# Moving index staging from GpSimd to VectorE and most of the variance-plus-eps step to ScalarE

A Trainium2 kernel in raw Bass, reviewed for correctness before it was run.

## The reference

~~~python
import numpy as np
import jax
import jax.numpy as jnp
def _softmax(x, axis=-1):
    return jax.nn.softmax(x, axis=axis)
def _gelu(x):
    return jax.nn.gelu(x, approximate=True)
def _silu(x):
    return jax.nn.silu(x)
def _sigmoid(x):
    return jax.nn.sigmoid(x)
def _layernorm(x, axis=-1, eps=1e-05):
    m = jnp.mean(x, axis=axis, keepdims=True)
    v = jnp.var(x, axis=axis, keepdims=True)
    return (x - m) / jnp.sqrt(v + eps)
def _scatter_add(tgt, idx, src, axis=0):
    return tgt.at[idx].add(src)
def _segment_sum(src, seg, n):
    return jax.ops.segment_sum(src, seg, n)
kernel_name = 'mk_gnn_resnorm_d1_gnn_r64_60270e'
def setup_inputs(seed: int=0):
    np.random.seed(seed)
    _w = jnp.asarray
    def _rec_inputs():
        import jax
        import jax.numpy as jnp
        _gk = jax.random.key(seed)
        x = -0.000202 + 1 * jax.random.normal(jax.random.fold_in(_gk, 1), (50000, 128), jnp.float32)
        src = jax.random.randint(jax.random.fold_in(_gk, 2), (12500,), 0, 50000, jnp.int32)
        dst = jnp.minimum((50000 * jax.random.uniform(jax.random.fold_in(_gk, 3), (12500,)) ** 2.0).astype(jnp.int32), 49999)
        _o = jnp.argsort(dst, stable=True)
        src = src[_o]
        dst = dst[_o]
        edge_attr_128 = -5.16925e-05 + 1.00005 * jax.random.normal(jax.random.fold_in(_gk, 11), (12500, 128), jnp.float32)
        return (x, src, dst, edge_attr_128)
    x, src, dst, edge_attr_128 = _rec_inputs()
    def _L0_gnn_setup():
        import jax, jax.numpy as jnp
        import numpy as np
        N_NODES = 50000
        N_EDGES = 12500
        X_DIM = 128
        HID = 128
        IN_CH = X_DIM + HID
        OUT_CH = 128
        key = jax.random.key(seed)
        ks = jax.random.split(key, 10)
        x = jax.random.normal(ks[0], (N_NODES, X_DIM), dtype=jnp.float32)
        edge_index = jax.random.randint(ks[1], (2, N_EDGES), 0, N_NODES, dtype=jnp.int64)
        edge_attr = jax.random.normal(ks[2], (N_EDGES, HID), dtype=jnp.float32)
        def lin(k, fan_in, fan_out):
            k1, k2 = jax.random.split(k)
            bound = 1.0 / np.sqrt(fan_in)
            W = jax.random.uniform(k1, (fan_in, fan_out), minval=-bound, maxval=bound, dtype=jnp.float32)
            b = jax.random.uniform(k2, (fan_out,), minval=-bound, maxval=bound, dtype=jnp.float32)
            return (W, b)
        W0, b0 = lin(ks[3], IN_CH, HID)
        W2, b2 = lin(ks[4], HID, HID)
        W3, b3 = lin(ks[5], HID, OUT_CH)
        return {'x': x, 'edge_index': edge_index, 'edge_attr': edge_attr, 'W0': W0, 'b0': b0, 'W2': W2, 'b2': b2, 'W3': W3, 'b3': b3}
    _L0_gnn_all = _L0_gnn_setup()
    _L0_gnn_in = {k: v for k, v in _L0_gnn_all.items() if k in ('W0', 'b0', 'W2', 'b2', 'W3', 'b3')}
    del _L0_gnn_all
    return {'x': x, 'src': src, 'dst': dst, 'edge_attr_128': edge_attr_128, 'L0_gnn_W0': _L0_gnn_in['W0'], 'L0_gnn_b0': _L0_gnn_in['b0'], 'L0_gnn_W2': _L0_gnn_in['W2'], 'L0_gnn_b2': _L0_gnn_in['b2'], 'L0_gnn_W3': _L0_gnn_in['W3'], 'L0_gnn_b3': _L0_gnn_in['b3']}
def reference(x, src, dst, edge_attr_128, L0_gnn_W0, L0_gnn_b0, L0_gnn_W2, L0_gnn_b2, L0_gnn_W3, L0_gnn_b3):
    import jax
    import jax.numpy as jnp
    def _L0_gnn_ref(x, edge_index, edge_attr, W0, b0, W2, b2, W3, b3):
        import jax, jax.numpy as jnp
        import numpy as np
        N_NODES = 50000
        N_EDGES = 12500
        X_DIM = 128
        HID = 128
        IN_CH = X_DIM + HID
        OUT_CH = 128
        edge_sum = jax.ops.segment_sum(edge_attr, edge_index[0], num_segments=x.shape[0])
        inputs = jnp.concatenate([x, edge_sum], axis=1)
        h = jax.nn.elu(inputs @ W0 + b0)
        h = jax.nn.elu(h @ W2 + b2)
        out = h @ W3 + b3
        return out
    edge_index = jnp.stack([src, dst])
    x = _layernorm(x + _L0_gnn_ref(x, edge_index, edge_attr_128, L0_gnn_W0, L0_gnn_b0, L0_gnn_W2, L0_gnn_b2, L0_gnn_W3, L0_gnn_b3), axis=-1)
    return x
_drawn_inputs = setup_inputs
def setup_inputs(seed=0):
    import zlib
    import numpy as np
    out = dict(_drawn_inputs(seed))
    spreads = {}
    factors = {'L0_gnn_b0': 5.114}
    for name, (base, spread) in spreads.items():
        noise = np.random.default_rng([zlib.crc32(name.encode()), seed]).standard_normal(out[name].shape)
        drawn = base * np.exp(spread * noise) if base else spread * noise
        out[name] = jnp.asarray(drawn.astype(out[name].dtype))
    for name, factor in factors.items():
        out[name] = (out[name] * factor).astype(out[name].dtype)
    return out
~~~

## The kernel before

This version passed the check below.

Parts that the change does not touch are left out, as marked.

~~~python
from contextlib import ExitStack
import concourse.bass as bass
from concourse import mybir
ALU = mybir.AluOpType
ACT = mybir.ActivationFunctionType
AX_X = mybir.AxisListType.X
F32 = mybir.dt.float32
BF16 = mybir.dt.bfloat16
I32 = mybir.dt.int32
P = 128
J = 4
EP = 125
DIG = 256
UNIT = 5
NPAY = 4
EPS = 1e-5
ROUND = 12582912.0
SKIP = 65536.0
def gnn_resnorm(nc, x, src, attr, W0, b0, W2, b2, W3, b3, key_rows, x_rows, out):
    N, F = x.shape
    E = src.shape[0]
    assert F == P and E % (EP * J) == 0 and N < DIG * DIG and N < SKIP
    EC = E // EP
    ROWS = J * P
    COLS = J * EP
    ND = -(-N // ROWS)
    NE = EC // J
    NI = ND + NE
    SLOTS = 4
    PASS = EC // UNIT
    LAG = 4
    STEPS = PASS + LAG
    FRONT = LAG * UNIT
    SC = FRONT + EC + FRONT
    HEAD = 4
    AT_PASS = (HEAD, HEAD + STEPS)
    AT_KEYS = HEAD + 2 * STEPS
    AT_SUMS = AT_KEYS + 4
    AT_GATHER = AT_SUMS + NE - 1
    AHEAD = 2
    LOOP_GATHER = (ND - 1 - AHEAD - AT_GATHER) // 4
    MID = AT_GATHER + 4 * LOOP_GATHER
    GATHER_END = AT_GATHER + NE - 1
    AT_EDGES = -(-(ND + 5) // 4) * 4
    LOOP_EDGES = (NI - AHEAD - AT_EDGES) // 4
    STEPS_END = NI + 5
    HALF = 16
    BLOCK = P // HALF
    BLOCKS = -(-EC // BLOCK)
    assert STEPS % 4 == 0 and (NE - 1) % 4 == 0 and EC % UNIT == 0 and HALF * HALF == DIG
    assert MID <= GATHER_END <= AT_EDGES and GATHER_END - NE + 1 + AHEAD < ND
    with ExitStack() as ctx:
        def sb(name, shape, dt=F32):
            return ctx.enter_context(nc.sbuf_tensor(name, shape, dt))
        def psum(name):
            return ctx.enter_context(nc.psum_tensor(name, [P, J * P], F32))
        def sem(name):
            return ctx.enter_context(nc.semaphore(name))
        xT_ps = psum("xT_ps")
        l1_ps = psum("l1_ps")
        l2_ps = psum("l2_ps")
        z_ps = [psum(f"z_ps{k}") for k in range(2)]
        rank_ps = [psum(f"rank_ps{k}") for k in range(2)]
# ... lines 64 to 71 left out
        w3_mean = sb("w3_mean", [P, 1])
        minus_one = sb("minus_one", [P, 1])
        bias_x = sb("bias_x", [P, 1])
        bias1 = sb("bias1", [P, 1])
        neg_bias1 = sb("neg_bias1", [P, 1])
        bias2 = sb("bias2", [P, 1])
        neg_bias2 = sb("neg_bias2", [P, 1])
        bias_rest = sb("bias_rest", [P, 2])
        bias_low = sb("bias_low", [P, 2], BF16)
        bias_parts = sb("bias_parts", [P, 2, 3])
        bias_rows = sb("bias_rows", [P, 2, P], BF16)
        ones_row = sb("ones_row", [P, J * P], BF16)
        neg_half = sb("neg_half", [P, J])
        diff_i = sb("diff_i", [P, P], I32)
        diff = sb("diff", [P, P])
        count_i = sb("count_i", [P, DIG], I32)
        count = sb("count", [P, DIG], BF16)
        prow_i = sb("prow_i", [P, 1], I32)
        ident = sb("ident", [P, P])
# ... lines 91 to 98 left out
        with ExitStack() as sorting:
            def sb_sort(name, shape, dt=F32):
                return sorting.enter_context(nc.sbuf_tensor(name, shape, dt))
# ... lines 102 to 166 left out
        dve_chain = sem("dve_chain")
        pool_waits = sem("pool_waits")
        sp_waits = sem("sp_waits")
        setup_mm = sem("setup_mm")
# ... lines 171 to 193 left out
        keyB_loaded = sem("keyB_loaded")
        index_ready = sem("index_ready")
        attr_idx_ready = sem("attr_idx_ready")
        attr_loaded = [sem(f"attr_loaded{k}") for k in range(SLOTS)]
        same_ready = sem("same_ready")
        same_free = sem("same_free")
# ... lines 200 to 202 left out
        last_w_ready = sem("last_w_ready")
        carry_ready = sem("carry_ready")
        x_loaded = [sem(f"x_loaded{k}") for k in range(SLOTS)]
        x_gathered = [sem(f"x_gathered{k}") for k in range(2)]
        x_stashed = [sem(f"x_stashed{k}") for k in range(2)]
        x_idx_ready = sem("x_idx_ready")
        out_idx_ready = sem("out_idx_ready")
        xT_ps_ready = sem("xT_ps_ready")
        xT_ready = sem("xT_ready")
        l1_ready = sem("l1_ready")
        exp1_ready = sem("exp1_ready")
        min1_ready = sem("min1_ready")
        h1_ready = sem("h1_ready")
        l2_ready = sem("l2_ready")
        exp2_ready = sem("exp2_ready")
        min2_ready = sem("min2_ready")
        h2_ready = sem("h2_ready")
        z_ready = sem("z_ready")
        ssq_ready = sem("ssq_ready")
        var_ready = sem("var_ready")
        rstd_ready = sem("rstd_ready")
        o_ready = sem("o_ready")
        stored = [sem(f"stored{k}") for k in range(SLOTS)]
        scattered = [sem(f"scattered{k}") for k in range(SLOTS)]
        DENSE_ON = [len(range(k, ND, SLOTS)) for k in range(SLOTS)]
        def at_least(eng, semaphore, const, reg=0):
            if isinstance(reg, int):
                if const + reg > 0:
                    eng.wait_ge(semaphore, const + reg)
            else:
                assert const >= 0, const
                eng.wait_ge(semaphore, reg + const)
        def carried_at_least(eng, carrier, semaphore, const, reg=0):
            at_least(eng, semaphore, const, reg)
            if not isinstance(reg, int):
                eng.sem_inc(carrier, 1)
        def cut(ap, const, reg, size):
            if isinstance(reg, int):
                return ap[:, const + reg:const + reg + size]
            return ap[:, bass.ds(reg + const, size)]
        def times(reg, k):
            return reg * k
        def on_pe(s):
            return AT_PASS[0] <= s < AT_KEYS
        def is_edge(c):
            return c >= ND
        def item_in(c):
            return 0 <= c < NI
        def cols(c):
            return COLS if is_edge(c) else ROWS
        def rows(c):
            return slice(0, EP if is_edge(c) else P)
        def none(*_):
            return []
        def walk(eng, step, hist=none, sort_batch=none, finish=none, first=none, before_sums=none, sums=none, middle=none,
                 gather=none, after_gather=none, last=none):
            for c in range(HEAD):
                step(c, 0, 0, hist(c))
# ... lines 261 to 292 left out
            for c in range(AT_EDGES + 4 * LOOP_EDGES, STEPS_END):
                step(c, 0, 0, [])
        def run(parts, beside):
            beside = list(beside)
            for part in parts:
# ... lines 298 to 304 left out
        def _(sp):
# ... lines 306 to 323 left out
            def stash(e, r):
                carried_at_least(sp, sp_waits, x_gathered[e % 2], 64 * (e // 2 + 1), times(r, 32))
                sp.dma_start(x_rows_of(e, r), xg_sb[0:EP, e % 2, :]).then_inc(x_stashed[e % 2], 16)
            def load(c, m4, m):
                k = c % SLOTS
                if not item_in(c):
                    return
                carried_at_least(sp, sp_waits, xT_ps_ready, c - SLOTS + 1, m4)
                if not is_edge(c):
                    sp.dma_start(x_sb[:, k, :], rows_of(x, c, m)).then_inc(x_loaded[k], 16)
                else:
                    e = c - ND
                    carried_at_least(sp, sp_waits, x_stashed[e % 2], 16 * (e // 2 + 1), times(m, 32))
                    sp.dma_start(x_sb[0:EP, k, :], x_rows_of(e, m4)).then_inc(x_loaded[k], 16)
            def step(c, m4, m, beside):
                load(c + AHEAD, m4, m)
                i = c - 4
                if 0 <= i < ND:
                    carried_at_least(sp, sp_waits, o_ready, i + 1, m4)
                    if i == ND - 1:
                        sp.wait_ge(stored[(i - 1) % SLOTS], 16 * DENSE_ON[(i - 1) % SLOTS])
                    sp.dma_start(rows_of(out, i, m), o_sb[:, i % SLOTS, :]).then_inc(stored[i % SLOTS], 16)
                for part in beside:
                    part()
# ... lines 348 to 355 left out
            for k in range(SLOTS):
                sp.wait_ge(stored[k], 16 * DENSE_ON[k])
        @block.gpsimd
        def _(pool):
            nc.gpsimd.iota(diff_i[:], pattern=[[1, P]], base=0, channel_multiplier=-1).then_inc(consts_made, 1)
            nc.gpsimd.iota(count_i[:], pattern=[[1, DIG]], base=0, channel_multiplier=0).then_inc(consts_made, 1)
            nc.gpsimd.iota(prow_i[:], pattern=[[0, 1]], base=0, channel_multiplier=1).then_inc(consts_made, 1)
            for table in (onehot, row_hot, col_hot, col_pay, nibble_hot):
                nc.gpsimd.memset(table[:], 0.0).then_inc(tables_cleared, 1)
            pool.wait_ge(biases_ready, 1)
            def sort_batch(n, t, r):
                def one(u):
                    def do():
                        d = n * STEPS * UNIT + UNIT * t + u
                        if u == 0:
                            carried_at_least(pool, pool_waits, pay_pool, d + UNIT, times(r, UNIT))
                            nc.gpsimd.tensor_copy(pay_last[0:EP, :], cut(pay[0:EP, NPAY - 1, :], FRONT + UNIT * (t - 3),
                                                                         times(r, UNIT), UNIT)).then_inc(pay_last_ready, 1)
                            carried_at_least(pool, pool_waits, pay_last_ready, n * STEPS + t + 1, r)
                        carried_at_least(pool, pool_waits, col_ready, d + 1, times(r, UNIT))
                        carried_at_least(pool, pool_waits, place_free, d + UNIT + 1, times(r, UNIT))
                        nc.gpsimd.tensor_scalar(col_pay[0:EP, UNIT * ((t - 3) % 2) + u, NPAY - 1, :],
                                                col_hot[0:EP, UNIT * ((t - 3) % 4) + u, :],
                                                pay_last[0:EP, u:u + 1], None, ALU.mult).then_inc(pay_pool, 1)
                    return do
                return [one(u) for u in range(UNIT)]
            def gather_attr(g, r):
                gp = g % SLOTS
                at_least(pool, attr_loaded[gp], 64 * (g // SLOTS), times(r, 64 // SLOTS))
                carried_at_least(pool, pool_waits, same_free, 2 * J + J * (g - SLOTS + 1), times(r, J))
                nc.gpsimd.tensor_copy(attr_idx[0:EP, gp, :], cut(edge_i[0:EP, :], J * g, times(r, J), J))\
                    .then_inc(attr_idx_ready, 1)
                carried_at_least(pool, pool_waits, attr_idx_ready, g + 1, r)
                for j in range(J):
                    nc.gpsimd.indirect_dma_start(
                        out=attr_sb[0:EP, gp, j, :], out_offset=None, in_=attr[:, :],
                        in_offset=bass.IndirectOffsetOnAxis(ap=attr_idx[0:EP, gp, j:j + 1], axis=0),
                    ).then_inc(attr_loaded[gp], 16)
            def gather_x(e, r):
                gp = e % 2
                at_least(pool, x_stashed[gp], 16 * (e // 2), times(r, 8))
                nc.gpsimd.tensor_copy(x_idx[0:EP, gp, :], cut(key_i[0:EP, :], J * e, times(r, J), J))\
                    .then_inc(x_idx_ready, 1)
                carried_at_least(pool, pool_waits, x_idx_ready, e + 1, r)
                for j in range(J):
                    nc.gpsimd.indirect_dma_start(
                        out=xg_sb[0:EP, gp, j * P:(j + 1) * P], out_offset=None, in_=x[:, :],
                        in_offset=bass.IndirectOffsetOnAxis(ap=x_idx[0:EP, gp, j:j + 1], axis=0),
                    ).then_inc(x_gathered[gp], 16)
            def scatter_out(c, m4, m):
                k = c % SLOTS
                e = c - ND
                at_least(pool, scattered[k], 64 * (e // SLOTS), times(m, 64))
                carried_at_least(pool, pool_waits, o_ready, c + 1, m4)
                nc.gpsimd.tensor_copy(out_idx[0:EP, k, :], cut(target_i[0:EP, :], e * J, times(m4, J), J))\
                    .then_inc(out_idx_ready, 1)
                carried_at_least(pool, pool_waits, out_idx_ready, e + 1, m4)
                for j in range(J):
                    nc.gpsimd.indirect_dma_start(
                        out=out[:, :], out_offset=bass.IndirectOffsetOnAxis(ap=out_idx[0:EP, k, j:j + 1], axis=0),
                        in_=o_sb[0:EP, k, j * P:(j + 1) * P], in_offset=None,
                        bounds_check=N - 1, oob_is_err=False,
                    ).then_inc(scattered[k], 16)
            def step(c, m4, m, beside):
                for part in beside:
                    part()
                if item_in(c - 5) and is_edge(c - 5):
                    scatter_out(c - 5, m4, m)
                if item_in(c - 3):
                    i = c - 3
                    q = rows(i)
                    carried_at_least(pool, pool_waits, ssq_ready, i + 1, m4)
                    nc.gpsimd.tensor_scalar(var_eps[q, i % 2, :], ssq[q, i % 2, :], EPS, None, ALU.add).then_inc(var_ready, 1)
                    at_least(pool, var_ready, i + 1, m4)
                    carried_at_least(pool, pool_waits, o_ready, i - 1, m4)
                    nc.gpsimd.tensor_tensor(rstd[q, i % 2, :], var_eps[q, i % 2, :], neg_half[q, :], ALU.pow)\
                        .then_inc(rstd_ready, 1)
            def finish(n):
                if n < 2:
                    pool.wait_ge(pay_ready, 2 * n + 1)
            def first():
                pool.wait_ge(index_ready, 1)
                gather_attr(0, 0)
                gather_attr(1, 0)
            def last():
                for k in range(SLOTS):
                    pool.wait_ge(stored[k], 16 * DENSE_ON[k])
            walk(pool, step, finish=finish, first=first, last=last,
                 sort_batch=sort_batch,
                 sums=lambda g, r: [lambda: gather_attr(g + 2, r)] if g + 2 < NE else [],
                 middle=lambda: gather_x(0, 0),
                 gather=lambda e, r: [lambda: gather_x(e + 1, r)])
            for k in range(SLOTS):
                pool.wait_ge(scattered[k], 64 * len([i for i in range(ND, NI) if i % SLOTS == k]))
        @block.tensor
        def _(pe):
            T = nc.tensor
            def small_products():
# ... lines 454 to 463 left out
                T.matmul(l2_ps[:, 0:1], center[:], b_in[:, 2:3], start=True, stop=False)
                T.matmul(l2_ps[:, 0:1], w3c[:], minus_one[:], start=False, stop=True).then_inc(setup_mm, 1)
                pe.wait_ge(b3_ready, 2)
                T.matmul(z_ps[0][:, 0:1], w0x[:], bias_x[:], start=True, stop=True).then_inc(setup_mm, 1)
# ... lines 468 to 521 left out
            def first():
# ... lines 523 to 526 left out
                T.transpose(perm_ps[0:EC, 0:EP], key[0:EP, 0:EC], ident[0:EP, 0:EP]).then_inc(key_mm, 1)
                pe.wait_ge(index_ready, 1)
            def sums(g, r):
                def one(j):
                    def do():
                        if j == 0:
                            at_least(pe, attr_loaded[g % SLOTS], 64 * (g // SLOTS + 1), times(r, 64 // SLOTS))
                            at_least(pe, sum_ready, g, r)
                        at_least(pe, same_ready, J * g + j + 1, times(r, J))
# ... lines 536 to 538 left out
                    return do
                return [one(j) for j in range(J)]
            def middle():
                for part in sums(NE - 1, 0):
                    part()
                pe.wait_ge(last_ready, 1)
                T.matmul(perm_ps[0:EC, 0:P], lastT[:], w0e[:], start=True, stop=True).then_inc(last_mm, 1)
            def add_bias(ps, k, n, done):
                T.matmul(ps, bias_rows[0:3, k, :], ones_row[0:3, 0:n], start=False, stop=True).then_inc(done, 1)
            def layer1(c, m4, m):
                n = cols(c)
                at_least(pe, xT_ready, c + 1, m4)
                at_least(pe, h1_ready, c, m4)
                ps = l1_ps[:, 0:n]
                if on_pe(c + 1):
                    T.matmul(ps, w0x[:], xT[:, c % SLOTS, 0:n], start=True, stop=False)
                    add_bias(ps, 0, n, l1_ready)
                    return
                if not is_edge(c):
                    T.matmul(ps, w0x[:], xT[:, c % SLOTS, 0:n], start=True, stop=True).then_inc(l1_ready, 1)
                    return
                e = c - ND
                T.matmul(ps, w0x[:], xT[:, c % SLOTS, 0:n], start=True, stop=False)
                T.matmul(ps, w0e[:], cut(sumT[:, :], e * COLS, times(m, 4 * COLS), COLS), start=False, stop=False)
                at_least(pe, carry_ready, e + 1, m4)
                T.matmul(ps, last_w[0:EC, :], carry[0:EC, c % 2, :], start=False, stop=True).then_inc(l1_ready, 1)
            def turn(c, m4, m):
                q = EP if is_edge(c) else P
                at_least(pe, x_loaded[c % SLOTS], 16 * (c // SLOTS + 1), times(m, 16))
                at_least(pe, xT_ready, c, m4)
                for j in range(J):
                    mm = T.transpose(xT_ps[:, j * q:(j + 1) * q], x_sb[0:q, c % SLOTS, j * P:(j + 1) * P],
                                     ident[0:q, 0:q])
                mm.then_inc(xT_ps_ready, 1)
            def layer2(c, m4):
                n = cols(c)
                at_least(pe, h1_ready, c + 1, m4)
                at_least(pe, h2_ready, c, m4)
                if on_pe(c + 2):
                    T.matmul(l2_ps[:, 0:n], w2[:], h1[:, c % 2, 0:n], start=True, stop=False)
                    add_bias(l2_ps[:, 0:n], 1, n, l2_ready)
                else:
                    T.matmul(l2_ps[:, 0:n], w2[:], h1[:, c % 2, 0:n], start=True, stop=True).then_inc(l2_ready, 1)
            def layer3(c, m4):
                q = EP if is_edge(c) else P
                at_least(pe, h2_ready, c + 1, m4)
                at_least(pe, o_ready, c - 1, m4)
# ... lines 586 to 590 left out
            def step(c, m4, m, beside):
                parts = []
                if item_in(c - 1):
                    parts.append(lambda: layer1(c - 1, m4, m))
                if item_in(c):
                    parts.append(lambda: turn(c, m4, m))
                if item_in(c - 2):
                    parts.append(lambda: layer2(c - 2, m4))
                if item_in(c - 3):
                    parts.append(lambda: layer3(c - 3, m4))
                run(parts, beside)
# ... lines 602 to 604 left out
        def _(act):
            A = nc.scalar
            def sort_batch(n, t, r):
                def one(u):
                    def do():
                        d = n * STEPS * UNIT + UNIT * t + u
# ... lines 611 to 619 left out
            def finish(n):
                if n < 2:
                    act.wait_ge(pay_ready, 2 * n + 1)
            def copy_sums(g, r):
                def do():
                    at_least(act, same_free, 2 * J + J * (g + 1), times(r, J))
                    A.copy(cut(sumT[:, :], COLS * g, times(r, COLS), COLS), rank_ps[g % 2][:, 0:COLS]).then_inc(sum_ready, 1)
                return [list] * J + [do]
            def turned(c, m4):
                n = cols(c)
                at_least(act, xT_ps_ready, c + 1, m4)
                at_least(act, z_ready, c - SLOTS + 1, m4)
                A.activation(xT[:, c % SLOTS, 0:n], xT_ps[:, 0:n], ACT.Identity, bias=bias_x[:, 0:1]).then_inc(xT_ready, 1)
            def exp(c, m4, ps, ready, bias, e, free, done):
                n = cols(c)
                at_least(act, ready, c + 1, m4)
                at_least(act, free, c - 1, m4)
                A.activation(e[:, c % 2, 0:n], ps[:, 0:n], ACT.Exp, bias=bias[:, 0:1]).then_inc(done, 1)
            def squares(c, m4):
                q = rows(c)
                at_least(act, z_ready, c + 1, m4)
                at_least(act, rstd_ready, c - 1, m4)
                at_least(act, ssq_ready, c, m4)
                for j in range(J):
                    t = A.activation(sq[q, j, :], z_ps[c % 2][q, j * P:(j + 1) * P], ACT.Square,
                                     scale=float(P) ** -0.5, accum_out=ssq[q, c % 2, j:j + 1])
                t.then_inc(ssq_ready, 1)
            def step(c, m4, m, beside):
                parts = []
                if item_in(c - 1):
                    parts.append(lambda: exp(c - 1, m4, l1_ps, l1_ready, minus_one if on_pe(c) else bias1, e1,
                                             h1_ready, exp1_ready))
                if item_in(c):
                    parts.append(lambda: turned(c, m4))
                if item_in(c - 2):
                    parts.append(lambda: exp(c - 2, m4, l2_ps, l2_ready, minus_one if on_pe(c) else bias2, e2,
                                             h2_ready, exp2_ready))
                if item_in(c - 3):
                    parts.append(lambda: squares(c - 3, m4))
                run(parts, beside)
            act.wait_ge(biases_ready, 1)
            walk(act, step, finish=finish, sort_batch=sort_batch, sums=copy_sums,
                 middle=lambda: copy_sums(NE - 1, 0)[-1]())
        @block.vector
        def _(dve):
            chain = [0]
            def link(ins):
# ... lines 667 to 669 left out
            V = nc.vector
            def constants():
                dve.wait_ge(consts_made, 3)
                V.memset(zeros[:], 0.0)
                V.memset(minus_one[:], -1.0)
                V.memset(neg_half[:], -0.5)
                V.memset(ones[:], 1.0)
                V.memset(pay[:], 0.0)
                V.memset(pos[:], 0.0)
                V.memset(ones_f[:], 1.0)
                V.memset(ones_row[:], 1.0)
                V.memset(zeros_b[:], 0.0)
                V.memset(key[:], -1.0)
# ... lines 683 to 688 left out
                V.tensor_scalar(ident[:], diff[:], 0.0, None, ALU.is_equal)
                V.tensor_scalar(center[:], diff[:], 0.0, -1.0 / P, ALU.is_equal, ALU.add)
                V.tensor_copy(pay[0:EP, 2, FRONT:FRONT + EC], prow_i[0:EP, 0:1].to_broadcast([EP, EC]))
                V.tensor_copy(pay[0:EP, 3, FRONT:FRONT + EC], count_i[0:EP, 0:EC])
# ... lines 693 to 699 left out
            def biases():
# ... lines 701 to 704 left out
                dve.wait_ge(setup_mm, 1)
                V.tensor_copy(bias_x[:], l2_ps[:, 0:1]).then_inc(b3_ready, 1)
                link(V.tensor_scalar(bias2[:], l1_ps[:, 0:1], b_in[:, 1:2], None, ALU.add))
                V.tensor_scalar(neg_bias2[:], bias2[:], -1.0, None, ALU.mult)
# ... lines 709 to 764 left out
            def sort_batch(n, t, r):
# ... lines 766 to 779 left out
                def quotient():
                    at_least(dve, rank_free, d0 + 2, reg)
                    V.tensor_scalar(cut(quot[0:EP, :], old, reg, UNIT), cut(pos[0:EP, :], old, reg, UNIT),
                                    1.0 / EP, -(EP // 2) / EP, ALU.mult, ALU.add).then_inc(place_known, 1)
                def column():
                    at_least(dve, place_known, k + 1, r3)
                    V.tensor_scalar(cut(pos_col[0:EP, :], old, reg, UNIT), cut(quot[0:EP, :], old, reg, UNIT),
                                    ROUND, ROUND, ALU.add, ALU.subtract).then_inc(place_known, 1)
                def row():
                    at_least(dve, place_known, k + 2, r3)
                    V.scalar_tensor_tensor(out=cut(pos_row[0:EP, :], old, reg, UNIT), in0=cut(pos_col[0:EP, :], old, reg, UNIT),
                                           scalar=-float(EP), in1=cut(pos[0:EP, :], old, reg, UNIT),
                                           op0=ALU.mult, op1=ALU.add).then_inc(place_known, 1)
                def hots(u):
                    if u == 0:
                        at_least(dve, place_known, k + 3, r3)
                    at_least(dve, place_free, d0 + u + 1, reg)
                    slot = UNIT * ((t - 2) % 4) + u
                    V.tensor_scalar(row_hot[0:EP, slot, :], count[0:EP, 0:EP], cut(pos_row[0:EP, :], old + u, reg, 1), None,
                                    ALU.is_equal)
                    V.tensor_scalar(col_hot[0:EP, slot, :], count[0:EP, 0:EC], cut(pos_col[0:EP, :], old + u, reg, 1), None,
                                    ALU.is_equal).then_inc(col_ready, 1)
                return [lambda: (extract(-1), digit(0), quotient(), digit(1), column()),
                        lambda: (extract(0), row(), digit(2), hots(0)),
                        lambda: (extract(1), hots(1)),
                        lambda: (extract(2), digit(3), hots(2)),
                        lambda: (extract(3), digit(4), hots(3), hots(4))]
            def finish(n):
                if n == 0:
                    starts()
                    dve.sem_inc(pay_ready, 1)
                else:
                    dve.wait_ge(permuted, n)
                    V.tensor_copy(pay[0:EP, :, FRONT:FRONT + EC], perm_ps[0:EP, 0:NPAY * EC].rearrange("p (k c) -> p k c", k=NPAY))\
                        .then_inc(pay_ready, 1)
                dve.wait_ge(pay_ready, 2 * n + 1)
                if n < 2:
                    dve.wait_ge(rank_ready, 2 + n * (STEPS * UNIT + 1))
                    V.memset(onehot[:], 0.0).then_inc(pay_ready, 1)
                    dve.wait_ge(pay_ready, 2 * n + 2)
            def first():
                V.scalar_tensor_tensor(out=edge_f[0:EP, :], in0=pay[0:EP, 2, FRONT:FRONT + EC], scalar=float(EC),
                                       in1=pay[0:EP, 3, FRONT:FRONT + EC], op0=ALU.mult, op1=ALU.add)
                V.scalar_tensor_tensor(out=key[0:EP, 0:EC], in0=pay[0:EP, 0, FRONT:FRONT + EC], scalar=float(DIG),
                                       in1=pay[0:EP, 1, FRONT:FRONT + EC], op0=ALU.mult, op1=ALU.add).then_inc(key_ready, 1)
                dve.wait_ge(key_ready, 1)
                V.tensor_copy(key_i[0:EP, :], key[0:EP, 0:EC])
                V.tensor_copy(edge_i[0:EP, :], edge_f[0:EP, :])
                dve.wait_ge(key_mm, 2)
                V.tensor_copy(keyT[0:EC, :], perm_ps[0:EC, 0:EP]).then_inc(keyT_ready, 1)
                link(V.tensor_tensor(dup[0:EP, :], key[0:EP, 0:EC], rank_ps[0][0:EP, 0:EC], ALU.is_equal))
                link(V.scalar_tensor_tensor(out=target[0:EP, :], in0=dup[0:EP, :], scalar=SKIP, in1=key[0:EP, 0:EC],
                                            op0=ALU.mult, op1=ALU.add))
                V.tensor_copy(target_i[0:EP, :], target[0:EP, :]).then_inc(index_ready, 1)
            def before_sums():
                dve.wait_ge(keyB_loaded, 16)
                for part in sums(-1, 0):
                    part()
            def sums(g, r):
                def one(j):
                    def do():
                        c = J * (g + 1) + j
                        at_least(dve, same_free, c + 1, times(r, J))
                        V.tensor_scalar(same[0:EP, c % (2 * J), :], cut(keyB[0:EP, :], EP * c, times(r, J * EP), EP),
                                        cut(key[0:EP, :], c, times(r, J), 1), None, ALU.is_equal).then_inc(same_ready, 1)
                    return do
                return [one(j) for j in range(J)]
            def middle():
                dve.wait_ge(sum_ready, NE)
                last = sumT[:, :].rearrange("p (c e) -> p c e", e=EP)[:, :, EP - 1]
                V.tensor_copy(lastT[:], last).then_inc(last_ready, 1)
                dve.wait_ge(last_ready, 1)
                V.memset(last, 0.0)
                dve.wait_ge(last_mm, 1)
                V.tensor_copy(last_w[0:EC, :], perm_ps[0:EC, 0:P]).then_inc(last_w_ready, 1)
            def elu(s, c, m4, ps, bias, neg_bias, e, exp_ready, mn, min_ready, h, used, done):
                n = cols(c)
                at_least(dve, exp_ready, c + 1, m4)
                if on_pe(s):
                    at_least(dve, used, c - 1, m4)
                    V.scalar_tensor_tensor(out=h[:, c % 2, 0:n], in0=e[:, c % 2, 0:n], scalar=1.0, in1=ps[:, 0:n],
                                           op0=ALU.min, op1=ALU.max).then_inc(done, 1)
                    return
                at_least(dve, done, c - 1, m4)
                V.tensor_scalar(mn[:, c % 2, 0:n], e[:, c % 2, 0:n], 1.0, bias[:, 0:1], ALU.min, ALU.add).then_inc(min_ready, 1)
                at_least(dve, min_ready, c + 1 - (2 * STEPS if s >= AT_KEYS else 0), m4)
                at_least(dve, used, c - 1, m4)
                V.scalar_tensor_tensor(out=h[:, c % 2, 0:n], in0=ps[:, 0:n], scalar=neg_bias[:, 0:1],
                                       in1=mn[:, c % 2, 0:n], op0=ALU.max, op1=ALU.add).then_inc(done, 1)
            def carries(c, m4, m):
                e = c - ND
                at_least(dve, l1_ready, c - 1, m4)
                if c == ND:
                    dve.wait_ge(last_w_ready, 1)
                V.tensor_scalar(carry[0:EC, c % 2, :], cut(keyB[0:EC, :], e * COLS, times(m, 4 * COLS), COLS),
                                keyT[0:EC, EP - 1:EP], None, ALU.is_equal).then_inc(carry_ready, 1)
            def normalise(c, m4, m):
                k = c % SLOTS
                q = rows(c)
                at_least(dve, rstd_ready, c + 1, m4)
                if not is_edge(c):
                    at_least(dve, stored[k], 16 * (c // SLOTS), times(m, 16))
                else:
                    if c - SLOTS < ND:
                        dve.wait_ge(stored[k], 16 * DENSE_ON[k])
                    at_least(dve, scattered[k], 64 * ((c - ND) // SLOTS), times(m, 64))
                V.tensor_tensor(o_sb[q, k, :].rearrange("p (j f) -> p j f", j=J),
                                z_ps[c % 2][q, :].rearrange("p (j f) -> p j f", j=J),
                                rstd[q, c % 2, :].rearrange("p (j a) -> p j a", a=1).to_broadcast([q.stop, J, P]),
                                ALU.mult).then_inc(o_ready, 1)
            def step(c, m4, m, beside):
                def first_layer():
                    if item_in(c) and is_edge(c):
                        carries(c, m4, m)
                    if item_in(c - 1):
                        elu(c, c - 1, m4, l1_ps, bias1, neg_bias1, e1, exp1_ready, m1, min1_ready, h1, l2_ready, h1_ready)
                def second_layer():
                    if item_in(c - 4):
                        normalise(c - 4, m4, m)
                    if item_in(c - 2):
                        elu(c, c - 2, m4, l2_ps, bias2, neg_bias2, e2, exp2_ready, m2, min2_ready, h2, z_ready, h2_ready)
                run([list, first_layer, second_layer], beside)
            constants()
            biases()
            digits()
            walk(dve, step, hist=hist, sort_batch=sort_batch, finish=finish, first=first, before_sums=before_sums,
                 sums=sums, middle=middle)
_INS = ['x', 'src', 'edge_attr_128', 'L0_gnn_W0', 'L0_gnn_b0', 'L0_gnn_W2', 'L0_gnn_b2', 'L0_gnn_W3', 'L0_gnn_b3']
def kernel(**inputs):
    import numpy as _np
    import concourse.bacc as _bacc
    from concourse import mybir as _mybir
    from concourse.bass_utils import run_bass_kernel_spmd as _run
    nc = _bacc.Bacc("TRN2", target_bir_lowering=False, num_devices=1)
    arrays, args = {}, []
    for name in _INS:
        a = _np.ascontiguousarray(inputs[name])
        arrays[f"in_{name}_dram"] = a
        args.append(nc.dram_tensor(f"in_{name}_dram", a.shape, _mybir.dt.from_np(a.dtype), kind="ExternalInput").ap())
    key_rows = nc.dram_tensor("key_rows_dram", inputs['src'].shape, _mybir.dt.float32, kind="Internal").ap()
    out = nc.dram_tensor("out_0_dram", inputs['x'].shape, _mybir.dt.float32, kind="ExternalOutput").ap()
    x_rows = nc.dram_tensor('x_rows_dram', (inputs['src'].shape[0] // J, J * inputs['x'].shape[1]), _mybir.dt.float32, kind='Internal').ap()
# ... lines 922 to 925 left out
~~~

## The change

The change takes small operations off GpSimd. VectorE now copies the index columns for the attribute gathers, the x gathers and the output scatters, so GpSimd only issues the indirect DMAs. Outside the sort, ScalarE adds eps to the row variance with an Identity activation and a bias column. During the two sort passes GpSimd keeps that add, and it always computes the power of -0.5.

~~~diff
--- before.py
+++ after.py
@@ -80,8 +80,9 @@
         bias_low = sb("bias_low", [P, 2], BF16)
         bias_parts = sb("bias_parts", [P, 2, 3])
         bias_rows = sb("bias_rows", [P, 2, P], BF16)
         ones_row = sb("ones_row", [P, J * P], BF16)
+        eps = sb("eps", [P, 1])
         neg_half = sb("neg_half", [P, J])
         diff_i = sb("diff_i", [P, P], I32)
         diff = sb("diff", [P, P])
         count_i = sb("count_i", [P, DIG], I32)
@@ -205,9 +206,8 @@
         x_loaded = [sem(f"x_loaded{k}") for k in range(SLOTS)]
         x_gathered = [sem(f"x_gathered{k}") for k in range(2)]
         x_stashed = [sem(f"x_stashed{k}") for k in range(2)]
         x_idx_ready = sem("x_idx_ready")
-        out_idx_ready = sem("out_idx_ready")
         xT_ps_ready = sem("xT_ps_ready")
         xT_ready = sem("xT_ready")
         l1_ready = sem("l1_ready")
         exp1_ready = sem("exp1_ready")
@@ -241,9 +241,9 @@
                 return ap[:, const + reg:const + reg + size]
             return ap[:, bass.ds(reg + const, size)]
         def times(reg, k):
             return reg * k
-        def on_pe(s):
+        def in_sort(s):
             return AT_PASS[0] <= s < AT_KEYS
         def is_edge(c):
             return c >= ND
         def item_in(c):
@@ -380,23 +380,18 @@
                     return do
                 return [one(u) for u in range(UNIT)]
             def gather_attr(g, r):
                 gp = g % SLOTS
-                at_least(pool, attr_loaded[gp], 64 * (g // SLOTS), times(r, 64 // SLOTS))
                 carried_at_least(pool, pool_waits, same_free, 2 * J + J * (g - SLOTS + 1), times(r, J))
-                nc.gpsimd.tensor_copy(attr_idx[0:EP, gp, :], cut(edge_i[0:EP, :], J * g, times(r, J), J))\
-                    .then_inc(attr_idx_ready, 1)
                 carried_at_least(pool, pool_waits, attr_idx_ready, g + 1, r)
                 for j in range(J):
                     nc.gpsimd.indirect_dma_start(
                         out=attr_sb[0:EP, gp, j, :], out_offset=None, in_=attr[:, :],
                         in_offset=bass.IndirectOffsetOnAxis(ap=attr_idx[0:EP, gp, j:j + 1], axis=0),
                     ).then_inc(attr_loaded[gp], 16)
             def gather_x(e, r):
                 gp = e % 2
-                at_least(pool, x_stashed[gp], 16 * (e // 2), times(r, 8))
-                nc.gpsimd.tensor_copy(x_idx[0:EP, gp, :], cut(key_i[0:EP, :], J * e, times(r, J), J))\
-                    .then_inc(x_idx_ready, 1)
+                carried_at_least(pool, pool_waits, x_stashed[gp], 16 * (e // 2), times(r, 8))
                 carried_at_least(pool, pool_waits, x_idx_ready, e + 1, r)
                 for j in range(J):
                     nc.gpsimd.indirect_dma_start(
                         out=xg_sb[0:EP, gp, j * P:(j + 1) * P], out_offset=None, in_=x[:, :],
@@ -404,13 +399,9 @@
                     ).then_inc(x_gathered[gp], 16)
             def scatter_out(c, m4, m):
                 k = c % SLOTS
                 e = c - ND
-                at_least(pool, scattered[k], 64 * (e // SLOTS), times(m, 64))
                 carried_at_least(pool, pool_waits, o_ready, c + 1, m4)
-                nc.gpsimd.tensor_copy(out_idx[0:EP, k, :], cut(target_i[0:EP, :], e * J, times(m4, J), J))\
-                    .then_inc(out_idx_ready, 1)
-                carried_at_least(pool, pool_waits, out_idx_ready, e + 1, m4)
                 for j in range(J):
                     nc.gpsimd.indirect_dma_start(
                         out=out[:, :], out_offset=bass.IndirectOffsetOnAxis(ap=out_idx[0:EP, k, j:j + 1], axis=0),
                         in_=o_sb[0:EP, k, j * P:(j + 1) * P], in_offset=None,
@@ -423,19 +414,19 @@
                     scatter_out(c - 5, m4, m)
                 if item_in(c - 3):
                     i = c - 3
                     q = rows(i)
-                    carried_at_least(pool, pool_waits, ssq_ready, i + 1, m4)
-                    nc.gpsimd.tensor_scalar(var_eps[q, i % 2, :], ssq[q, i % 2, :], EPS, None, ALU.add).then_inc(var_ready, 1)
+                    if in_sort(c):
+                        carried_at_least(pool, pool_waits, ssq_ready, i + 1, m4)
+                        nc.gpsimd.tensor_scalar(var_eps[q, i % 2, :], ssq[q, i % 2, :], EPS, None, ALU.add).then_inc(var_ready, 1)
                     at_least(pool, var_ready, i + 1, m4)
                     carried_at_least(pool, pool_waits, o_ready, i - 1, m4)
                     nc.gpsimd.tensor_tensor(rstd[q, i % 2, :], var_eps[q, i % 2, :], neg_half[q, :], ALU.pow)\
                         .then_inc(rstd_ready, 1)
             def finish(n):
                 if n < 2:
                     pool.wait_ge(pay_ready, 2 * n + 1)
             def first():
-                pool.wait_ge(index_ready, 1)
                 gather_attr(0, 0)
                 gather_attr(1, 0)
             def last():
                 for k in range(SLOTS):
@@ -549,9 +540,9 @@
                 n = cols(c)
                 at_least(pe, xT_ready, c + 1, m4)
                 at_least(pe, h1_ready, c, m4)
                 ps = l1_ps[:, 0:n]
-                if on_pe(c + 1):
+                if in_sort(c + 1):
                     T.matmul(ps, w0x[:], xT[:, c % SLOTS, 0:n], start=True, stop=False)
                     add_bias(ps, 0, n, l1_ready)
                     return
                 if not is_edge(c):
@@ -573,9 +564,9 @@
             def layer2(c, m4):
                 n = cols(c)
                 at_least(pe, h1_ready, c + 1, m4)
                 at_least(pe, h2_ready, c, m4)
-                if on_pe(c + 2):
+                if in_sort(c + 2):
                     T.matmul(l2_ps[:, 0:n], w2[:], h1[:, c % 2, 0:n], start=True, stop=False)
                     add_bias(l2_ps[:, 0:n], 1, n, l2_ready)
                 else:
                     T.matmul(l2_ps[:, 0:n], w2[:], h1[:, c % 2, 0:n], start=True, stop=True).then_inc(l2_ready, 1)
@@ -643,21 +634,27 @@
                 for j in range(J):
                     t = A.activation(sq[q, j, :], z_ps[c % 2][q, j * P:(j + 1) * P], ACT.Square,
                                      scale=float(P) ** -0.5, accum_out=ssq[q, c % 2, j:j + 1])
                 t.then_inc(ssq_ready, 1)
+            def variance(c, m4):
+                q = rows(c)
+                at_least(act, ssq_ready, c + 1, m4)
+                A.activation(var_eps[q, c % 2, :], ssq[q, c % 2, :], ACT.Identity, bias=eps[q, 0:1]).then_inc(var_ready, 1)
             def step(c, m4, m, beside):
                 parts = []
                 if item_in(c - 1):
-                    parts.append(lambda: exp(c - 1, m4, l1_ps, l1_ready, minus_one if on_pe(c) else bias1, e1,
+                    parts.append(lambda: exp(c - 1, m4, l1_ps, l1_ready, minus_one if in_sort(c) else bias1, e1,
                                              h1_ready, exp1_ready))
                 if item_in(c):
                     parts.append(lambda: turned(c, m4))
                 if item_in(c - 2):
-                    parts.append(lambda: exp(c - 2, m4, l2_ps, l2_ready, minus_one if on_pe(c) else bias2, e2,
+                    parts.append(lambda: exp(c - 2, m4, l2_ps, l2_ready, minus_one if in_sort(c) else bias2, e2,
                                              h2_ready, exp2_ready))
                 if item_in(c - 3):
                     parts.append(lambda: squares(c - 3, m4))
                 run(parts, beside)
+                if item_in(c - 3) and not in_sort(c):
+                    variance(c - 3, m4)
             act.wait_ge(biases_ready, 1)
             walk(act, step, finish=finish, sort_batch=sort_batch, sums=copy_sums,
                  middle=lambda: copy_sums(NE - 1, 0)[-1]())
         @block.vector
@@ -672,8 +669,9 @@
                 dve.wait_ge(consts_made, 3)
                 V.memset(zeros[:], 0.0)
                 V.memset(minus_one[:], -1.0)
                 V.memset(neg_half[:], -0.5)
+                V.memset(eps[:], EPS)
                 V.memset(ones[:], 1.0)
                 V.memset(pay[:], 0.0)
                 V.memset(pos[:], 0.0)
                 V.memset(ones_f[:], 1.0)
@@ -816,8 +814,18 @@
                 if n < 2:
                     dve.wait_ge(rank_ready, 2 + n * (STEPS * UNIT + 1))
                     V.memset(onehot[:], 0.0).then_inc(pay_ready, 1)
                     dve.wait_ge(pay_ready, 2 * n + 2)
+            def attr_indices(g, r):
+                gp = g % SLOTS
+                at_least(dve, attr_loaded[gp], 64 * (g // SLOTS), times(r, 64 // SLOTS))
+                V.tensor_copy(attr_idx[0:EP, gp, :], cut(edge_i[0:EP, :], J * g, times(r, J), J)).then_inc(attr_idx_ready, 1)
+            def x_indices(e, r):
+                gp = e % 2
+                at_least(dve, x_gathered[gp], 64 * (e // 2), times(r, 32))
+                V.tensor_copy(x_idx[0:EP, gp, :], cut(key_i[0:EP, :], J * e, times(r, J), J)).then_inc(x_idx_ready, 1)
+            def gather(e, r):
+                return [lambda: x_indices(e + 2, r)] if e + 2 < NE else []
             def first():
                 V.scalar_tensor_tensor(out=edge_f[0:EP, :], in0=pay[0:EP, 2, FRONT:FRONT + EC], scalar=float(EC),
                                        in1=pay[0:EP, 3, FRONT:FRONT + EC], op0=ALU.mult, op1=ALU.add)
                 V.scalar_tensor_tensor(out=key[0:EP, 0:EC], in0=pay[0:EP, 0, FRONT:FRONT + EC], scalar=float(DIG),
@@ -830,8 +838,11 @@
                 link(V.tensor_tensor(dup[0:EP, :], key[0:EP, 0:EC], rank_ps[0][0:EP, 0:EC], ALU.is_equal))
                 link(V.scalar_tensor_tensor(out=target[0:EP, :], in0=dup[0:EP, :], scalar=SKIP, in1=key[0:EP, 0:EC],
                                             op0=ALU.mult, op1=ALU.add))
                 V.tensor_copy(target_i[0:EP, :], target[0:EP, :]).then_inc(index_ready, 1)
+                dve.wait_ge(index_ready, 1)
+                for g in range(3):
+                    attr_indices(g, 0)
             def before_sums():
                 dve.wait_ge(keyB_loaded, 16)
                 for part in sums(-1, 0):
                     part()
@@ -842,10 +853,12 @@
                         at_least(dve, same_free, c + 1, times(r, J))
                         V.tensor_scalar(same[0:EP, c % (2 * J), :], cut(keyB[0:EP, :], EP * c, times(r, J * EP), EP),
                                         cut(key[0:EP, :], c, times(r, J), 1), None, ALU.is_equal).then_inc(same_ready, 1)
                     return do
-                return [one(j) for j in range(J)]
+                return [one(j) for j in range(J)] + ([lambda: attr_indices(g + 3, r)] if 0 <= g < NE - 3 else [])
             def middle():
+                x_indices(0, 0)
+                x_indices(1, 0)
                 dve.wait_ge(sum_ready, NE)
                 last = sumT[:, :].rearrange("p (c e) -> p c e", e=EP)[:, :, EP - 1]
                 V.tensor_copy(lastT[:], last).then_inc(last_ready, 1)
                 dve.wait_ge(last_ready, 1)
@@ -854,9 +867,9 @@
                 V.tensor_copy(last_w[0:EC, :], perm_ps[0:EC, 0:P]).then_inc(last_w_ready, 1)
             def elu(s, c, m4, ps, bias, neg_bias, e, exp_ready, mn, min_ready, h, used, done):
                 n = cols(c)
                 at_least(dve, exp_ready, c + 1, m4)
-                if on_pe(s):
+                if in_sort(s):
                     at_least(dve, used, c - 1, m4)
                     V.scalar_tensor_tensor(out=h[:, c % 2, 0:n], in0=e[:, c % 2, 0:n], scalar=1.0, in1=ps[:, 0:n],
                                            op0=ALU.min, op1=ALU.max).then_inc(done, 1)
                     return
@@ -876,14 +889,15 @@
             def normalise(c, m4, m):
                 k = c % SLOTS
                 q = rows(c)
                 at_least(dve, rstd_ready, c + 1, m4)
-                if not is_edge(c):
-                    at_least(dve, stored[k], 16 * (c // SLOTS), times(m, 16))
-                else:
+                if is_edge(c):
                     if c - SLOTS < ND:
                         dve.wait_ge(stored[k], 16 * DENSE_ON[k])
                     at_least(dve, scattered[k], 64 * ((c - ND) // SLOTS), times(m, 64))
+                    V.tensor_copy(out_idx[0:EP, k, :], cut(target_i[0:EP, :], (c - ND) * J, times(m, 4 * J), J))
+                else:
+                    at_least(dve, stored[k], 16 * (c // SLOTS), times(m, 16))
                 V.tensor_tensor(o_sb[q, k, :].rearrange("p (j f) -> p j f", j=J),
                                 z_ps[c % 2][q, :].rearrange("p (j f) -> p j f", j=J),
                                 rstd[q, c % 2, :].rearrange("p (j a) -> p j a", a=1).to_broadcast([q.stop, J, P]),
                                 ALU.mult).then_inc(o_ready, 1)
@@ -902,9 +916,9 @@
             constants()
             biases()
             digits()
             walk(dve, step, hist=hist, sort_batch=sort_batch, finish=finish, first=first, before_sums=before_sums,
-                 sums=sums, middle=middle)
+                 sums=sums, middle=middle, gather=gather)
 _INS = ['x', 'src', 'edge_attr_128', 'L0_gnn_W0', 'L0_gnn_b0', 'L0_gnn_W2', 'L0_gnn_b2', 'L0_gnn_W3', 'L0_gnn_b3']
 def kernel(**inputs):
     import numpy as _np
     import concourse.bacc as _bacc
~~~

## The check

The check is the build for the chip, then a run in the instruction-level simulator with its race detector on. The run must end, and the outputs must be finite and agree with the reference within bounds. The ways it can end:

A. it passes
B. a data race: two accesses to the same memory (SBUF, PSUM or DRAM) that nothing orders, a PSUM bank conflict among them
C. a semaphore race: a wait that different increments can meet, or an increment or clear that is not ordered with a wait and can change what the wait sees
D. deadlock or hang: instructions wait on each other for ever, whether the build finds the cycle, the simulator stops, or the run times out
E. NaN or inf turns up in an output or on the way
F. wrong values: finite, but they differ from the reference by more than the check allows
G. a read of memory that was never written or still holds another tile's data, or an access out of bounds
H. the build refuses the kernel: no space, an operand or instruction that the hardware rules do not allow, or a check of the builder such as low-precision accumulation
I. the chip stops the program with an error

## The review, before the run

Sizes: ND = 98, NE = 25, NI = 123, STEPS = 24. The sort covers steps 4 to 51, sums start at 56, gathers at 80 and the edge loop at 104.

**`var_ready` (least trusted).** It used to be incremented by GpSimd alone; now two engines increment it. ScalarE adds item 0 (step 3), GpSimd items 1 to 48 (steps 4 to 51), and ScalarE items 49 onward (step 52 on).

The first handover is ordered. GpSimd waits for `var_ready >= 1` at step 3, which only ScalarE can meet, and increments afterwards.

At the second handover, GpSimd at step 51 issues `tensor_scalar` for item 48 and waits for 49. Before that instruction completes the count is 48. ScalarE's increment for item 49 would also make it 49.

What holds ScalarE back at step 52:
- `at_least(act, rstd_ready, c - 1, m4)` in `squares(49)` asks for 48, so only items 0 to 47 are finished.
- `z_ready >= 50` comes from `layer3(49)`, which needs `h2_ready >= 50` and `o_ready >= 48`. VectorE supplies both in step 51, which normalises item 47.
- TensorE's `pe.wait_ge(index_ready, 1)` puts it behind VectorE's `first()`. That follows the permutation, which needs GpSimd's `pay_pool` work of step 50. GpSimd runs its `beside` parts before item 48's add, so this does not cover the add.
- `variance` itself waits only on ScalarE's own `ssq_ready`.

No visible chain runs from GpSimd's item 48 increment, or its wait for 49, to ScalarE's item 49 increment. Two different increments can meet that wait, and `pow` could then read `var_eps` before the add lands. The long key phase makes this unlikely in time, so values should agree, but an ordering check need not accept that. Item 47 is safe because `rstd_ready >= 48` follows its wait. From item 50 on, ScalarE is ordered through VectorE's `normalise(48)`.

**`var_eps`, `ssq`, `rstd`.** ScalarE writes slot c%2 after `rstd_ready >= c-1`, so `pow(c-2)` has read it. `rstd` keeps its `o_ready` wait. Safe apart from the handover.

**`attr_idx`.** VectorE makes three copies in `first()` and one per sum step. GpSimd's `gather_attr(g+2)` needs g+3 increments, which exist one step earlier. Reuse waits for `64 * (g // SLOTS)` on `attr_loaded`, and r*16 is 64 per four steps. `attr_sb` keeps its `same_free` wait. The test `g < NE - 3` sees only the loop's base g, so the final sum steps must be unrolled. The old `g + 2 < NE` needed the same; with the last four steps static, the final index is 24.

**`x_idx`, `xg_sb`.** `middle()` makes copies 0 and 1, and `gather` makes 2 to 24. Reuse of `x_idx` waits on `x_gathered`, and reuse of `xg_sb` waits on `x_stashed`. VectorE at step 80+e waits for a gather issued at GpSimd step 79+e, whose needs come from earlier VectorE steps. No cycle found.

**`out_idx`.** VectorE writes it after `scattered[k]` and before the multiply that increments `o_ready`. GpSimd waits for `o_ready >= c+1`. `row_hot` and `col_hot` already rely on the same engine order under one increment. The offset m*16 equals m4*4.

**Index sources.** `dve.wait_ge(index_ready, 1)` covers `edge_i`, `key_i` and `target_i`. GpSimd no longer reads them, and `attr_idx_ready` carries the order it lost.

**Numerics and build.** `eps` is written beside `minus_one`, before `biases_ready`. Identity with a bias column is already used in `turned`. Integer copies stay below 2^24, which the Trainium skill's "VectorE: DVE Perf Modes" gives as VectorE's exact range. One [128, 1] tensor is added. Every visible use of `on_pe` is renamed. Extra register expressions on VectorE are a small risk.

Chances: A 0.28, B 0.05, C 0.56, D 0.03, E 0.01, F 0.02, G 0.02, H 0.03, I 0.00.

Forecast: C

## The result

The version failed with a semaphore race.

~~~text
SemaphoreRace: Activation (I-5048) increments semaphore 165:var_ready from 49 to 50 and is not ordered after Pool (I-1178)'s wait for it >= 49, which can be met by Pool (I-1175) (incremented it to 49) and also by this update: on hardware the wait may pass after either.
~~~

## The repair

A later version passed the same check. Against the failing version:

~~~diff
--- before.py
+++ after.py
@@ -214,18 +214,19 @@
         min1_ready = sem("min1_ready")
         h1_ready = sem("h1_ready")
         l2_ready = sem("l2_ready")
         exp2_ready = sem("exp2_ready")
         min2_ready = sem("min2_ready")
         h2_ready = sem("h2_ready")
         z_ready = sem("z_ready")
         ssq_ready = sem("ssq_ready")
         var_ready = sem("var_ready")
+        var_by_pool = sem("var_by_pool")
         rstd_ready = sem("rstd_ready")
         o_ready = sem("o_ready")
         stored = [sem(f"stored{k}") for k in range(SLOTS)]
         scattered = [sem(f"scattered{k}") for k in range(SLOTS)]
         DENSE_ON = [len(range(k, ND, SLOTS)) for k in range(SLOTS)]
         def at_least(eng, semaphore, const, reg=0):
             if isinstance(reg, int):
                 if const + reg > 0:
                     eng.wait_ge(semaphore, const + reg)
@@ -411,20 +412,22 @@
                 for part in beside:
                     part()
                 if item_in(c - 5) and is_edge(c - 5):
                     scatter_out(c - 5, m4, m)
                 if item_in(c - 3):
                     i = c - 3
                     q = rows(i)
                     if in_sort(c):
                         carried_at_least(pool, pool_waits, ssq_ready, i + 1, m4)
-                        nc.gpsimd.tensor_scalar(var_eps[q, i % 2, :], ssq[q, i % 2, :], EPS, None, ALU.add).then_inc(var_ready, 1)
-                    at_least(pool, var_ready, i + 1, m4)
+                        nc.gpsimd.tensor_scalar(var_eps[q, i % 2, :], ssq[q, i % 2, :], EPS, None, ALU.add).then_inc(var_by_pool, 1)
+                        at_least(pool, var_by_pool, i + 1 - (HEAD - 3), m4)
+                    else:
+                        at_least(pool, var_ready, i + 1 - (2 * STEPS if c >= AT_KEYS else 0), m4)
                     carried_at_least(pool, pool_waits, o_ready, i - 1, m4)
                     nc.gpsimd.tensor_tensor(rstd[q, i % 2, :], var_eps[q, i % 2, :], neg_half[q, :], ALU.pow)\
                         .then_inc(rstd_ready, 1)
             def finish(n):
                 if n < 2:
                     pool.wait_ge(pay_ready, 2 * n + 1)
             def first():
                 gather_attr(0, 0)
                 gather_attr(1, 0)
~~~

## Which parts matter

Each of these was run through the same check:

- only the part of the repair at lines 223 to 223 (from `rstd_ready = sem("rstd_ready")`) of the failing version: failed with a semaphore race, as before

## Why

**The fault.** The change makes one semaphore, `var_ready`, count the work of two engines. GpSimd increments it inside the sort, under `if in_sort(c):`. ScalarE increments it elsewhere, in `variance`. GpSimd then waits for a running total that does not say which engine supplied it: `at_least(pool, var_ready, i + 1, m4)`.

**The count.** E is 12500 and EP is 125, so EC is 100, PASS is 20 and STEPS is 24. HEAD is 4 and AT_KEYS is 4 + 48 = 52, so `in_sort` holds for steps 4 to 51. Both engines handle item c - 3 at step c:
- ScalarE increments for item 0 at step 3.
- GpSimd increments for items 1 to 48 at steps 4 to 51.
- ScalarE increments again from item 49, at step 52.

**The message.** At step 51 GpSimd issues the add for item 48, which takes the count from 48 to 49, and then waits for 49. These fit Pool I-1175 and Pool I-1178. ScalarE's increment for item 49 is the one "from 49 to 50". If it came while the count was still 48, it would make 49 and meet the same wait.

**Why nothing orders them.** ScalarE's step 52 is tied to GpSimd's `rstd_ready` by `at_least(act, rstd_ready, c - 1, m4)` in `squares`. With c = 49 that asks for 48, which covers items 0 to 47 only.

The path through TensorE gives no more. `layer3(49)` waits for `o_ready` of 48, which is met by `normalise` of item 47. It also waits for `h2_ready` of 50, which VectorE's step 51 supplies. VectorE reads the `rstd` of item 48 only in step 52. So ScalarE may reach its increment with no proof that GpSimd has passed its wait for item 48.

From item 50 on, `rstd_ready` of 49 closes the gap. The first handover is ordered too, because GpSimd waits for item 0's count before its own first increment.

**The repair.** GpSimd's adds now increment `var_by_pool`, and GpSimd waits on that semaphore inside the sort. The target `i + 1 - (HEAD - 3)` is i: 1 for item 1 and 48 for item 48. Only GpSimd's own adds can meet it.

`var_ready` is now ScalarE's alone. After the sort its target drops by `2 * STEPS`, which is 48, so item 49 waits for 2: item 0 and item 49. Without that subtraction the wait would ask for 50, but the `rstd_ready` wait in `squares` would stop ScalarE before the count passed 3, so it would hang (not run).

This is a cure, since each wait on these two semaphores now has one producer. It does not merely hide the report.

**What the runs decide.** The declaration at line 223 alone failed as before, since nothing used the new semaphore. The changed increment and waits in GpSimd's `step` do the work, and they need the declaration. They were not run separately.

The moves of `attr_idx`, `x_idx` and `out_idx` to VectorE are not touched by the repair and stand in the version that passed, so they have no part in this failure.

**Not settled.** The simulator's report does not show that the early increment happened in the run, only that it was not excluded.

## On a chip

The missing order is real in the code, but no harm on a chip is shown: an early pass would let `pow` start before the add for item 48 had completed, and slot 0 of `var_eps` might then still hold item 46. The Trainium skill's "GPSIMD Engine Reference" says each core serves its own 16 partitions and starts the next instruction as soon as it finishes its share of the last; the add and the `pow` use the same partitions, which makes a stale value less likely, but the page does not say that the writes of that share have landed by then. ScalarE also needs `z_ready` of item 49 first, which makes the early increment unlikely in time.

## The review in hindsight

The review named the cause and the letter. The deciding step was to put a number on the only direct tie back to GpSimd: `at_least(act, rstd_ready, c - 1, m4)` "asks for 48, so only items 0 to 47 are finished". It then followed `z_ready` through `layer3(49)` to `normalise` of item 47 and found that path one item short as well. The tool message gives the same wait, 49, and the same two increments.

It was also right to clear the first handover and the later items, and to judge the moved index copies safe. The repaired version keeps those copies and passes.

One point is left open. It says "`pow` could then read `var_eps` before the add lands", which stands as a possibility: both instructions run on GpSimd over the same partitions, which makes a stale value on a chip less likely, but nothing shown excludes it.

## What to carry to other kernels

When work on one buffer passes from one engine to another part-way through a loop, check whether the two engines now increment the same semaphore. At each handover, take the last wait on the old producer and ask which line keeps the new producer's first increment behind it; a reuse wait that trails by one item, such as `c - 1` on a two-slot buffer, by itself leaves the item before open. One semaphore per producer, with the targets recounted on both sides, removed the race here.
